# A change to a kernel

A Trainium2 kernel in raw Bass. Each change is traced through the code before it is run; then its result is given, and at the end why.

## The inputs

From the reference program:

~~~python
kernel_name = 'mk_flamingo_gated_d2_seqx_r4_ec4d10'
~~~

The reference program's inputs, by name, type and shape:

~~~text
x: float32 [4, 1024, 256]
ctx_1024: float32 [4, 77, 256]
mask_BxSxS2_bk0: bool [4, 1024, 77]
mask_1x1xSxS2_bk0: bool [1, 1, 1024, 77]
g_xattn: float32 [2]
g_ffn: float32 [2]
L0_xattn_Wq: float32 [256, 256]
L0_xattn_Wk: float32 [256, 256]
L0_xattn_Wv: float32 [256, 256]
L0_ffn_A: float32 [6, 100, 16]
L0_ffn_B: float32 [6, 16, 256]
L0_ffn_w_gate: float32 [256, 6]
L0_ffn_wt_w: float32 [256, 256]
L0_ffn_wt_b: float32 [256]
L0_ffn_wd_w: float32 [256, 256]
L0_ffn_wd_b: float32 [256]
L0_ffn_scale: float32 [1]
L1_xattn_Wv: float32 [16, 16]
L1_xattn_Wk: float32 [16, 16]
L1_xattn_Wq: float32 [16, 16]
L1_xattn_Wo: float32 [256, 256]
L1_xattn_bo: float32 [256]
L1_ffn_g_info: float32 [12, 2, 256]
L1_ffn_W_qkv: float32 [256, 768]
L1_ffn_W_proj: float32 [256, 256]
L1_ffn_b_proj: float32 [256]
~~~

## The kernel

This version passes the check below. Parts that the changes do not touch are left out, as marked.

~~~python
from contextlib import ExitStack
import numpy as np
import concourse.bass as bass
from concourse import mybir
F32 = mybir.dt.float32
BF16 = mybir.dt.bfloat16
U8 = mybir.dt.uint8
ALU = mybir.AluOpType
ACT = mybir.ActivationFunctionType
AX = mybir.AxisListType.X
B, S, C = 4, 1024, 256
KX = 77
H, D = 16, 16
E, L, R = 6, 100, 16
REG = 5
P = 128
T = B * S
NT = T // P
NC = T // 512
TB = S // P
UNITS = B * 4
# ... lines 22 to 27 left out
def build_program(nc, ins, out):
    ctx = ExitStack()
    with ctx:
        def sb(name, shape, dt=F32):
            return ctx.enter_context(nc.sbuf_tensor(name, shape, dt))
        def sem(name):
            return ctx.enter_context(nc.semaphore(name))
        X = sb("X", [P, NT, C])
        R1 = sb("R1", [P, 8192])
# ... lines 37 to 45 left out
        identF = sb("identF", [P, P])
        identB = sb("identB", [P, P], BF16)
        gates = sb("gates", [P, 4])
        small = sb("small", [P, 544])
        ps = ctx.enter_context(nc.psum_tensor("ps", [P, 4096], F32))
        def bank(i, n=1):
            return ps[:, 512 * i:512 * (i + n)]
        W = sb("W", [P, 4608])
# ... lines 54 to 73 left out
        BW = sb("BW", [P, C])
        BWt = sb("BWt", [P, 2, 97])
        wo1 = sb("wo1", [P, 2, C])
        wproj = sb("wproj", [P, 2, C])
        bo1 = sb("bo1", [P, C])
        bp2 = sb("bp2", [P, C])
        w16 = sb("w16", [P, 3, 16])
        bd = sb("bd", [P, 3, P])
        blk = sb("blk", [P, 8])
        R2f = R2[:, :]
        R3f = R3[:, :]
# ... lines 85 to 90 left out
        s_ks = sem("setup_product")
        s_ksc = sem("setup_copied")
# ... lines 93 to 120 left out
        NB16 = E * R
# ... lines 122 to 133 left out
        wtie = small[:, 288:294]
        amx = small[:, 296:328].rearrange("p (i o) -> p i o", o=1)
        asum = small[:, 328:360].rearrange("p (i o) -> p i o", o=1)
        arec = small[:, 360:392].rearrange("p (i o) -> p i o", o=1)
# ... lines 138 to 145 stand in the diff
        s_ot = sem("onehot_transposed")
# ... lines 147 to 169 left out
        K1s = R2f[0:SR1, 0:2464].bitcast(BF16).rearrange("p (h n) -> p h n", h=H)
        V1a = R2f[0:KX, 2464:4512].rearrange("p (b h d) -> p b h d", b=B, h=H)
        mb1 = R2f[0:KX, 4512:5024].bitcast(BF16)
# ... lines 173 to 179 stand in the diff
        P1 = R3f[0:KX, 0:4096].rearrange("p (u j n) -> p u j n", u=2, j=4)
        PB = R3f[:, 4096:7168].bitcast(BF16).rearrange("p (u a j n) -> p u a j n", u=2, a=3, j=2)
# ... lines 182 to 191 stand in the diff
        s_k1c = sem("ctx_keys_copied")
# ... lines 193 to 211 left out
        s_sc = sem("scores1")
# ... lines 213 to 223 stand in the diff
        s_x3 = sem("x3_added")
# ... lines 225 to 229 left out
        def half_in(m):
# ... lines 231 to 236 stand in the diff
        CR = nc.dram_tensor("class_rows", (4, B, 4, S), BF16).ap()
        XNT3 = R2[:, :].rearrange("p (j t) -> p j t", j=2)
        KT = R1[:, :].rearrange("p (j t) -> p j t", j=2)
        V2 = R3[:, :].rearrange("p (u k n) -> p u k n", u=UNITS, k=TB)
# ... lines 241 to 257 left out
        PR = W[:, 0:4096].rearrange("p (u j n) -> p u j n", u=2, j=4)
        XNf = XN[:, :, :, :].rearrange("p u i c -> p (u i c)")
        Oe2 = XNf[:, 0:1024].rearrange("p (u n) -> p u n", u=2)
        mro = XNf[0:16, 1024:1152].bitcast(BF16).rearrange("p (u n) -> p u n", u=2)
# ... lines 262 to 268 stand in the diff
        sm2 = sb("sm2", [P, 936])
# ... lines 270 to 276 left out
        Rfull = sm2[:, 152:192].rearrange("p (g r) -> p g r", g=8)
        Rsel = sm2[:, 192:197]
        rmask = sm2[:, 200:208]
        regm = sm2[:, 208:240]
        QR = sm2[:, 240:280].rearrange("p (j b r) -> p j b r", j=2, b=B)
# ... lines 282 to 292 left out
        onesb = sm2[0:1, 676:708].bitcast(BF16)
        rmx = sm2[:, 708:712]
        rnm = sm2[:, 712:716]
# ... lines 296 to 301 left out
        s_qgl = sem("q_g_loaded")
# ... lines 303 to 310 stand in the diff
        s_qs = sem("q_squared")
        s_qm = sem("q_part_m")
        s_kh = sem("k_part_h")
# ... lines 314 to 320 stand in the diff
        s_qw = [sem(f"q_parts_written{n}") for n in range(2)]
        s_kw2 = [sem(f"k_parts_written{n}") for n in range(2)]
        s_qrr = sem("register_queries_kept")
# ... lines 324 to 332 left out
        s_crl = sem("register_key_row_loaded")
        s_rq = sem("register_scores")
        s_rm = sem("register_chain")
        s_rex = sem("register_probs")
        s_rpt = sem("register_probs_transposed")
        s_rpc = sem("register_probs_copied")
        s_rv = sem("register_values")
        s_rk = sem("register_masked")
        s_rsm = sem("register_summed")
        s_rgn = sem("register_kept")
# ... lines 343 to 359 left out
        OnT2 = W[:, 0:2048].rearrange("p (u j n) -> p u j n", u=2, j=2)
        CLS_DONE = 23
        STACK2_DMAS = 14
# ... lines 363 to 376 stand in the diff
            add_tiles(2)
            PROLOGUE.append(("register transposes", b))
            add_tiles(2)
            PROLOGUE.append(("register values", b))
# ... lines 381 to 386 stand in the diff
        PLAN = [[("tile", n)] for n in range(32)]
        PLAN[2].insert(0, ("rows", 1))
        PLAN[18].insert(0, ("rows", 0))
# ... lines 390 to 421 left out
        def _(sp):
# ... lines 423 to 459 left out
            for n, p in enumerate(K_ORDER):
                sp.dma_start(K1s[16 * n:16 * n + 16],
                             KXP[p].rearrange("(h d) n -> d h n", d=D)).then_inc(s_k1s, 16)
# ... lines 463 to 466 left out
            def load_x_stack(u):
                b, hg = u // 4, u % 4
                if u >= 3:
                    sp.wait_ge(s_sc, 8 * (u - 2))
                for n, p in enumerate(Q_ORDER):
                    sp.dma_start(Xs[u % 3][16 * n:16 * n + 16],
                                 XP[p, 64 * hg:64 * hg + 64, S * b:S * b + S]
# ... lines 474 to 479 stand in the diff
                    sp.wait_ge(s_pw[0], 16 * (b + 1))
                    sp.wait_ge(s_pw[1], 16 * (b + 1))
# ... lines 482 to 492 stand in the diff
                sp.wait_ge(filled, c + 1)
                for a in range(3):
                    sp.dma_start(dst[a, rows, t].rearrange("(j p) n -> p j n", p=P),
                                 PB2[:, c % 2, a]).then_inc(written[c % 2], 16)
# ... lines 497 to 499 left out
            def load_parts(u, j):
                for dst, parts, order in ((QST[j], QP, Q_ORDER), (KST[j], KP, K_ORDER)):
                    for n, a in enumerate(order):
                        src = parts[a].rearrange("(u j d) t -> u d j t", u=UNITS, d=D)
                        sp.dma_start(dst[16 * n:16 * n + 16], src[u]).then_inc(s_stk[j], 16)
# ... lines 505 to 537 left out
            for n in range(2):
                sp.wait_ge(s_qw[n], 48 * (NC // 2))
                sp.wait_ge(s_kw2[n], 48)
# ... lines 541 to 545 left out
            for k in (2, 0, 1, 3):
                for b in range(B):
                    row = TB * (B * k + b)
# ... lines 549 to 558 stand in the diff
            sp.wait_ge(s_qp, 3 * NC)
            for n in range(2):
                sp.wait_ge(s_kw2[n], 48 * (NC // 2))
            load_parts(0, 0)
            load_max_stacks(1, 1)
            def store_row(j, half, filled, n, stored):
# ... lines 565 to 567 left out
                sp.dma_start(QST[j][MAX_ROW:MAX_ROW + 1, :, 512 * half:512 * half + 512],
                             MR[half].rearrange("(h q) n -> h (q n)", h=4).unsqueeze(0)).then_inc(s_row[half], 16)
# ... lines 570 to 592 left out
        def _(pool):
# ... lines 594 to 656 left out
            for m in range(2 * UNITS):
# ... lines 658 to 661 left out
                if m in (20, 23, 26, 29):
                    b = (m - 20) // 3
                    pool.wait_ge(s_xn, NC * 2 + 2 * b + 2)
                    xs = X[:, TB * b:TB * b + TB, :]
                    pool.tensor_tensor(xs, xs, bo1[:, :].unsqueeze(1).to_broadcast([P, TB, C]), ALU.add).then_inc(s_xb, 1)
                    pool.wait_ge(s_xb, b + 1)
            pool.memset(Rfull, 0.0).then_inc(s_c2, 1)
            pool.memset(regm, 0.0).then_inc(s_c2, 1)
            pool.memset(ones2, 1.0).then_inc(s_c2, 1)
            pool.memset(onesb, 1.0).then_inc(s_c2, 1)
            pool.wait_ge(s_c2, 4)
            for q in range(2):
                v = Rfull[64 * q:64 * q + 64]
                pool.affine_select(out=v, in_=v, compare_op=ALU.not_equal, fill=1.0, base=0,
                                   pattern=[[-REG, 8], [-1, REG]], channel_multiplier=1).then_inc(s_c2, 1)
                pool.wait_ge(s_c2, 5 + q)
            for b in range(B):
                pool.memset(regm[0:REG, TB * b:TB * b + 1], 1.0).then_inc(s_c2, 1)
# ... lines 680 to 686 stand in the diff
                pool.tensor_tensor(PB2[:, c % 2, 2], resQ[:, c % 2], PB2[:, c % 2, 1], ALU.subtract).then_inc(s_ql, 1)
                if c == 1:
                    ln_rstd(3, [B - 1])
            for c in range(NC):
                pool.wait_ge(s_km, c + 1)
                pool.tensor_tensor(PB2[:, c % 2, 2], resK, PB2[:, c % 2, 1], ALU.subtract).then_inc(s_kl, 1)
            for n in range(2):
                pool.wait_ge(s_kw2[n], 48 * (NC // 2))
# ... lines 695 to 697 left out
            for j in range(2):
                pool.memset(VST[j][:, :, :, D:D + 1], 1.0).then_inc(s_vpre, 1)
            pool.wait_ge(s_vf, NC)
            def stage_values(u, j):
                pool.tensor_copy(VST[j][:, :, :, 0:D].unsqueeze(1),
                                 V2[:, bass.ds(u, 1)].rearrange("p u k (j d) -> p u k j d", j=4)).then_inc(s_vst, 1)
# ... lines 704 to 706 left out
            pool.wait_ge(s_qp, 3 * NC)
# ... lines 708 to 718 stand in the diff
        @block.scalar
        def _(act):
            act.wait_ge(s_g, 32)
            act.activation(gates[:, :], graw, ACT.Tanh).then_inc(s_gt, 1)
            for n, (dst, i, rows, cols) in enumerate(
                    [(kT0[:, j, :], 4 + j, P, 308) for j in range(2)]
                    + [(KW0[:, j, :], 6 + j, P, 308) for j in range(2)]):
                act.wait_ge(s_ks, n + 1)
                act.copy(dst, bank(i)[0:rows, 0:cols]).then_inc(s_ksc, 1)
            for n in range(2):
                act.wait_ge(s_ks, 5 + n)
                act.copy(V0[:, 2 * n:2 * n + 2, :], bank(4 + n)[0:KX, :].rearrange("p (b n) -> p b n", b=2)).then_inc(s_ksc, 1)
# ... lines 731 to 737 left out
            for b in range(B):
                act.wait_ge(s_nb0, 3 * b + 3)
# ... lines 740 to 749 stand in the diff
            ln_copy(1, lambda c: y_copy(c - 1) if c >= 1 else None)
            y_copy(NC - 1)
            act.wait_ge(s_k1, 1)
            act.copy(k1T, bank(0, 2).rearrange("p (j n) -> p j n", j=2)[:, :, 0:308]).then_inc(s_k1c, 1)
            act.wait_ge(s_k1, 2)
            act.copy(kpart[:, 0], bank(2, 2).rearrange("p (j n) -> p j n", j=2)[:, :, 0:308]).then_inc(s_k1c, 1)
            for c in range(NC):
                act.wait_ge(s_ot, c + 1)
                act.copy(OHT[:, 512 * c:512 * c + 512], bank(4 + c % 2)[0:98, :]).then_inc(s_otc, 1)
# ... lines 759 to 804 left out
            def stage_rows1(m):
# ... lines 806 to 808 left out
# ... lines 809 to 817 stand in the diff
# ... lines 818 to 828 left out
# ... lines 829 to 839 stand in the diff
                         bank(4, 2).rearrange("p (j t) -> p j t", j=2)).then_inc(s_xt, 1)
            def copy_sums(c):
# ... lines 842 to 844 left out
                act.copy(sums, bank(0)).then_inc(s_smc, 1)
# ... lines 846 to 862 left out
            for c in range(NC):
                act.wait_ge(s_qp, NC + 2 * c + 1)
                if c >= 2:
                    act.wait_ge(s_kw2[c % 2], 48 * (c // 2))
                else:
                    act.wait_ge(s_qw[c % 2], 48 * (NC // 2))
                act.copy(PB2[:, c % 2, 0], k_pair(c).rearrange("p (j t) -> p j t", j=2)).then_inc(s_kh, 1)
                if c == 0:
                    copy_sums(NC - 1)
                act.wait_ge(s_krs, c + 1)
                act.copy(PB2[:, c % 2, 1], resK).then_inc(s_km, 1)
# ... lines 874 to 879 stand in the diff
                    act.wait_ge(s_rpt, b)
                act.activation(Pn, bank(4, 2), ACT.Exp, bias=rnm[:, b:b + 1], scale=0.25,
                               accum_out=rden[:, b:b + 1]).then_inc(s_rex, 1)
                act.wait_ge(s_rpt, b + 1)
                if b >= 1:
                    act.wait_ge(s_rv, b)
                act.copy(PnT, bank(6, 2).rearrange("p (k n) -> p k n", k=TB)).then_inc(s_rpc, 1)
            act.wait_ge(s_rv, B)
# ... lines 888 to 913 left out
            for u in range(UNITS):
# ... lines 915 to 921 stand in the diff
        @block.tensor
        def _(pe):
# ... lines 924 to 988 left out
            for j in range(2):
# ... lines 990 to 1002 stand in the diff
                    pe.wait_ge(s_yc, c - 1)
                for j in range(2):
                    mm = pe.matmul(bank(5 + c % 2)[0:NB16 + E, :], ballg[:, j, :], XNT[:, j, 512 * c:512 * c + 512],
# ... lines 1006 to 1113 left out
            def max_product1(u, qs):
                b, hg = u // 4, u % 4
# ... lines 1116 to 1137 left out
            def scores1(m):
                u, q = m // 2, m % 2
                b, hg = u // 4, u % 4
# ... lines 1141 to 1154 left out
            def values1(m):
                u = m // 2
                pe.wait_ge(s_e1, 4 * m + 4)
                if m >= 1:
                    pe.wait_ge(s_oc, m)
                for j in range(4):
# ... lines 1161 to 1173 stand in the diff
            keep_warm(4, 16)
            for m in range(2 * UNITS):
                scores1(m)
                if m >= 1:
# ... lines 1178 to 1212 stand in the diff
                pe.wait_ge(s_xn, NC * 3 + c + 1)
# ... lines 1214 to 1240 left out
            def projection(o, kind, c):
# ... lines 1242 to 1246 left out
                mm.then_inc(s_qp, 1)
            def value_projection(c):
                for i in range(4):
                    for j in range(2):
                        mm = pe.matmul(bank(6 + i // 2)[:, C * (i % 2):C * (i % 2) + C],
# ... lines 1252 to 1259 stand in the diff
                if c + 1 < NC:
# ... lines 1261 to 1271 left out
            for c in range(NC):
                if c >= 2:
                    pe.wait_ge(s_krs, c - 1)
                else:
# ... lines 1276 to 1281 stand in the diff
                    pe.wait_ge(s_qr, NC)
                else:
                    pe.wait_ge(s_vf, c)
# ... lines 1285 to 1287 left out
                if c == 3:
                    pe.wait_ge(s_sc2, 9)
                    pe.transpose(bank(0)[0:2, 0:P], mm2, identF[:, :]).then_inc(s_cp, 1)
# ... lines 1291 to 1293 left out
                if c == 5:
# ... lines 1295 to 1331 stand in the diff
                return bank(2 * ((p + 1) % 2), 2)
# ... lines 1333 to 1371 left out
            def body_pe(u, j, loads, last=False):
# ... lines 1373 to 1407 left out
                if last:
# ... lines 1409 to 1415 stand in the diff
                    register_scores(arg)
                elif what == "register transposes":
                    register_transposes(arg)
                elif what == "register values":
                    register_values(arg)
                elif what == "register sum":
# ... lines 1422 to 1427 stand in the diff
                    else:
# ... lines 1429 to 1435 left out
            pe.wait_ge(s_rgn, B)
# ... lines 1437 to 1443 left out
            for u in range(UNITS):
                body_pe(u, u % 2, (u + 1) // 2 + 1, last=u + 1 == UNITS)
            pe.wait_ge(s_avg, 1)
# ... lines 1447 to 1453 stand in the diff
                        mm = pe.transpose(bank(2 * (c % 2) + j)[:, P * i:P * i + P],
                                          On2[:, t, C * b + P * j:C * b + P * j + P], identF[:, :])
                mm.then_inc(s_onT, 1)
            transposes2(0)
            for c in range(NC):
# ... lines 1459 to 1465 stand in the diff
                    o = bank(4 + 2 * (c % 2) + i // 2)[:, C * (i % 2):C * (i % 2) + C]
# ... lines 1467 to 1469 left out
                mm.then_inc(s_wo, 1)
        @block.vector
        def _(dve):
# ... lines 1473 to 1518 left out
            def xattn0_batch(b):
# ... lines 1520 to 1524 left out
                for g in range(4):
                    dve.wait_ge(s_o0, 4 * b + g + 1)
                    xs = X[:, TB * b + 2 * g:TB * b + 2 * g + 2, :]
# ... lines 1528 to 1531 left out
            def gated_ln(c):
                dve.wait_ge(s_xn, NC + c + 1)
                xs = X[:, 4 * c:4 * c + 4, :]
# ... lines 1535 to 1600 left out
            def add_log(c):
                xs = X[:, 4 * c:4 * c + 4, :]
# ... lines 1603 to 1645 left out
            def maxima1(m, between=lambda: None):
                u, v = m // 2, slice(4 * (m % 2), 4 * (m % 2) + 4)
                if m >= 4:
                    dve.wait_ge(s_mt, m - 3)
# ... lines 1650 to 1667 stand in the diff
                n = half_in(m)
                if m + 2 < 2 * UNITS:
# ... lines 1670 to 1677 stand in the diff
            dve.wait_ge(s_bd, 5)
            dve.wait_ge(s_qgl, 16)
# ... lines 1680 to 1687 stand in the diff
                for c in (2 * b, 2 * b + 1):
                    dve.wait_ge(s_wo, c + 1)
                    dve.wait_ge(s_xb, b + 1)
                    xs = X[:, 4 * c:4 * c + 4, :]
                    dve.scalar_tensor_tensor(xs, bank(4 + 2 * (c % 2), 2).rearrange("p (i n) -> p i n", i=4),
                                             gates[:, 1:2], xs, ALU.mult, ALU.add).then_inc(s_x3, 1)
# ... lines 1694 to 1697 left out
            def aggregate3(b):
                for i in range(TB * b, TB * b + TB):
                    dve.wait_ge(s_st, NT * 3 + i + 1)
                    ins_ = dve.bn_aggr(mv[:, i, :], stats[:, i, :])
# ... lines 1702 to 1707 stand in the diff
                if b == 0:
# ... lines 1709 to 1746 left out
            def class_chain(c):
# ... lines 1748 to 1767 left out
                if c == 4:
# ... lines 1769 to 1776 left out
                    link(dve.tensor_tensor(cls[:, 1, :], tmp32, regm, ALU.add))
                    link(dve.tensor_scalar(cls[:, 0, :], cls[:, 1, :], -1.0, 1.0, ALU.mult, ALU.add))
                    link(dve.tensor_scalar(cls[:, 2, :], tmp32, -BIG, None, ALU.mult))
                    link(dve.tensor_scalar(cls[:, 3, :], cls[:, 0, :], -BIG, None, ALU.mult))
# ... lines 1781 to 1795 stand in the diff
                b, t = c // 2, 4 * (c % 2)
                for g in range(4):
                    vv = dve.tensor_copy(V2[:, 4 * b + g, t:t + 4, :],
# ... lines 1799 to 1821 stand in the diff
                dve.wait_ge(s_rc2, b + 1)
                dve.wait_ge(s_rv, b + 1)
                if b >= 1:
                    dve.wait_ge(s_rsm, b)
                for j in range(2):
                    v = slice(64 * j, 64 * j + 64)
                    dve.scalar_tensor_tensor(omk[v, j].rearrange("p (g d) -> p g d", g=8),
                                             bank(6)[v, 0:P].rearrange("p (g d) -> p g d", g=8), rrd[v, b:b + 1],
                                             rmask[v].unsqueeze(2).to_broadcast([64, 8, D]), ALU.mult,
                                             ALU.mult).then_inc(s_rk, 1)
# ... lines 1832 to 1843 left out
            def normalise2(n, o, u, half):
                O = o.rearrange("p (q j d) -> p q j d", q=4, j=4)
# ... lines 1846 to 1850 left out
                dst = On2[:, 4 * half:4 * half + 4, 64 * u:64 * u + 64].rearrange("p q (j d) -> p q j d", j=4)
# ... lines 1852 to 1884 left out
            dve.wait_ge(s_bfree, small_turn(UNITS - 1, "out", 1) + 1)
            dve.scalar_tensor_tensor(On2[0:REG, 0, :], On2[0:REG, 0, :], 0.5,
                                     regn.rearrange("p b c -> p (b c)"), ALU.mult,
# ... lines 1888 to 1894 stand in the diff
# ... lines 1895 to 1939 left out
~~~

## The check

Each version is built for the chip and then run in the instruction-level simulator with its race detector on. The run must end, and the outputs must be finite and agree with the reference within bounds. A version can fail by a data race, a semaphore race, a deadlock, NaN or inf, wrong values, a read of memory that it has not written, or a refusal by the build. The simulator fills memory that was never written with NaN and refuses most reads of bytes that still belong to an earlier tile.

## Change 1, to the kernel above

~~~diff
--- before.py
+++ after.py
@@ -138,8 +138,6 @@
         fscale = small[:, 392:393]
         s_wf = sem("ffn0_weights_loaded")
         s_fc = sem("ffn0_constants")
-        s_fs = sem("ffn0_setup_product")
-        s_fsc = sem("ffn0_setup_copied")
         s_xg = sem("gated_ln_added")
         s_gl = sem("gate_logits")
         s_gc = sem("gate_chain")
@@ -173,7 +171,7 @@
         M1u = R2f[0:KX, 5024:5280].bitcast(U8)
         I4 = R2f[0:KX, 5280:5434].bitcast(BF16)
         mrow1 = R2f[SR:SR1, 5434:5946].bitcast(BF16).rearrange("p (u n) -> p u n", u=2)
-        Oe = R2f[:, 6100:7124].rearrange("p (u n) -> p u n", u=2)
+        Oe = [R2f[:, a:a + 512] for a in (6100, 6612, 7168, 7680)]
         k1T = R5[:, 0:616].rearrange("p (j n) -> p j n", j=2)
         kr1 = R5[:, 616:1232].rearrange("p (j n) -> p j n", j=2)
         kpart = R5[:, 1232:2156].bitcast(BF16).rearrange("p (a j n) -> p a j n", a=3, j=2)
@@ -182,10 +180,10 @@
         xres = R4[:, 2048:4096].rearrange("p (u j n) -> p u j n", u=2, j=2)
         Xs = [v.bitcast(BF16).rearrange("p (j n) -> p j n", j=4)
               for v in (R4[0:SR1, 0:2048], R5[0:SR1, 0:2048], R5[0:SR1, 2048:4096])]
-        On = R1[:, :].rearrange("p (i c) -> p i c", i=NT)
-        OnT = R3f[:, 0:2048].rearrange("p (u j n) -> p u j n", u=2, j=2)
+        OT1 = R1[:, :].rearrange("p (j b t) -> p j b t", j=2, b=B)
+        Rd1 = R2f[:, 5946:6074].rearrange("p (u q n) -> p u q n", u=2, q=2)
+        Den1 = W[:, 2152:3176].rearrange("p (q n) -> p q n", q=2)
         Mn = small[:, 464:496].bitcast(BF16).rearrange("p (u q j) -> p u q j", u=2, q=8)
-        rc1 = small[:, 528:544].rearrange("p (q j) -> p q j", q=4)
         s_w1 = sem("layer1_weights_loaded")
         s_bd = sem("block_diagonals_made")
         s_k1 = sem("ctx_keys_product")
@@ -213,11 +211,13 @@
         s_e1 = sem("probs1")
         s_pv = sem("values1_product")
         s_oc = sem("out1_copied")
-        s_ot1 = sem("out1_transposed")
-        s_rc = sem("out1_recip")
-        s_on = sem("out1_normalised")
-        s_gb = sem("gated_bias")
-        s_xb = sem("bias_added")
+        s_od1 = [sem(f"out1_sorted{n}") for n in range(2)]
+        s_dd1 = [sem(f"out1_factors_moved{n}") for n in range(2)]
+        s_db1 = [sem(f"out1_factors_spread{n}") for n in range(2)]
+        s_ri1 = sem("out1_recip")
+        s_nd1 = sem("out1_divided")
+        s_gb = sem("gated_biases")
+        s_xb = sem("biases_added")
         s_onT = sem("heads_transposed")
         s_onc = sem("heads_copied")
         s_wo = sem("projected")
@@ -231,6 +231,8 @@
             return HALVES.get(m)
         def score_bank1(n):
             return bank(4 + n % 3)
+        DN1 = nc.dram_tensor("sum_rows1", (2, 2, 8, 512), F32).ap()
+        DR1 = nc.dram_tensor("sum_factors1", (2, 2, 8, 512), F32).ap()
         QP = nc.dram_tensor("q_parts", (3, B * C, S), BF16).ap()
         KP = nc.dram_tensor("k_parts", (3, B * C, S), BF16).ap()
         MR = nc.dram_tensor("max_rows", (2, 16, P), BF16).ap()
@@ -262,7 +264,7 @@
         crow = XNf[0:1, 0:2048].bitcast(BF16)
         Pn = W[:, 0:1024]
         PnT = W[:, 1024:2048].rearrange("p (k n) -> p k n", k=TB)
-        Qbd = W[:, 2048:2560].rearrange("p (b j n) -> p b j n", b=B, j=2)
+        Qbd = W[:, 2816:3328].rearrange("p (b j n) -> p b j n", b=B, j=2)
         omk = W[:, 2560:2816].rearrange("p (j n) -> p j n", j=2)
         rn2 = W[:, 2816:3328]
         dt2 = W[:, 3328:3840]
@@ -303,8 +305,6 @@
         s_qc = sem("q_g_chain")
         s_qk = sem("q_g_product")
         s_c2 = sem("class_constants")
-        s_gb2 = sem("gated_bias2")
-        s_xb2 = sem("bias2_added")
         s_qp = sem("qkv_product")
         s_qh = sem("q_part_h")
         s_qf = sem("q_copied")
@@ -314,7 +314,6 @@
         s_km = sem("k_part_m")
         s_qr = sem("q_residue")
         s_krs = sem("k_residue")
-        s_kf = sem("k_copied")
         s_vf = sem("v_copied")
         s_ql = sem("q_part_l")
         s_kl = sem("k_part_l")
@@ -363,14 +362,13 @@
         QM_ORDER, KM_ORDER, CLS_ROW, MROWS = (0, 0, 1), (0, 1, 0), 48, 50
         MSTACK_DMAS = (12 + 3 * 2 + 4 + 2)
         LEAD = 6
-        PROLOGUE, left = [("register scores", 0)], list(range(32 - LEAD))
+        PROLOGUE, left = [], list(range(32 - LEAD))
         def add_tiles(n):
             for a in left[:n]:
                 PROLOGUE.append(("tile", a))
                 if a == 15:
                     PROLOGUE.append(("rows", 0))
             del left[:n]
-        add_tiles(2)
         for b in range(B):
             if b + 1 < B:
                 PROLOGUE.append(("register scores", b + 1))
@@ -381,6 +379,7 @@
             add_tiles(1)
             PROLOGUE.append(("register sum", b))
             add_tiles(1)
+        add_tiles(2)
         assert not left
         SHIFT = 2
         ORDER = [(n + SHIFT) % 16 for n in range(16)]
@@ -474,6 +473,42 @@
                                  .rearrange("(j d) t -> d j t", d=D)).then_inc(s_xs[u % 3], 16)
             write_parts(0)
             write_parts(1)
+            def sort_out1(m):
+                u, q = m // 2, m % 2
+                b, rows, j = u // 4, 64 * (u % 2), u // 2 % 2
+                sp.wait_ge(s_oc, m + 1)
+                for h in range(4):
+                    v = slice(rows + 16 * h, rows + 16 * h + 16)
+                    sp.dma_start(OT1[v, j, b, 512 * q:512 * q + 512],
+                                 Oe[m % 4][32 * h:32 * h + 16, :]).then_inc(s_od1[q], 16)
+                sp.dma_start(DN1[u // 2 % 2, q, 4 * (u % 2):4 * (u % 2) + 4],
+                             Oe[m % 4][16:P:32, :]).then_inc(s_od1[q], 16)
+            def load_sums1(k):
+                for q in range(2):
+                    sp.wait_ge(s_od1[q], 80 * (2 * k + 2))
+                    sp.dma_start(Rd1[:, k % 2, q, :],
+                                 DN1[k % 2, q].rearrange("g (a n) -> (g a) n", a=16)).then_inc(s_dd1[q], 16)
+            def store_factors1(k):
+                for q in range(2):
+                    sp.wait_ge(s_ri1, 2 * k + q + 1)
+                    sp.dma_start(DR1[k % 2, q].rearrange("g (a n) -> (g a) n", a=16),
+                                 Rd1[:, k % 2, q, :]).then_inc(s_dd1[q], 16)
+            def spread_factors1(k):
+                for q in range(2):
+                    sp.wait_ge(s_dd1[q], 32 * k + 32 + (16 if k == UNITS // 2 - 2 else 0))
+                    if k >= 1:
+                        sp.wait_ge(s_nd1, 2 * (k - 1) + q + 1)
+                    sp.dma_start(Den1[:, q, :], DR1[k % 2, q].unsqueeze(1).to_broadcast([8, 16, 512])
+                                 ).then_inc(s_db1[q], 16)
+            def store_sums1(u):
+                for m in (2 * u, 2 * u + 1):
+                    sort_out1(m)
+                if u >= 3 and u % 2 == 1:
+                    store_factors1((u - 3) // 2)
+                if u >= 4 and u % 2 == 0:
+                    spread_factors1((u - 4) // 2)
+                if u >= 2 and u % 2 == 0:
+                    load_sums1((u - 2) // 2)
             for u in range(UNITS):
                 b = u // 4
                 if u % 4 == 0:
@@ -482,11 +517,19 @@
                 load_x_stack(u)
                 for c in WRITES.get(u, ()):
                     write_parts(c)
+                if u >= 3:
+                    store_sums1(u - 3)
             sp.wait_ge(s_ksc, 6)
             sp.wait_ge(s_ks, 6)
             sp.dma_start(wqkv, ins["wqkv"].rearrange("(j p) n -> p j n", p=P)).then_inc(s_wq3, 16)
             sp.dma_start(qgc, ins["g_info"][0, 0].rearrange("(j p) -> p j", p=P),
                          allow_slow_non_contiguous=True).then_inc(s_qgl, 16)
+            for u in range(UNITS - 3, UNITS):
+                store_sums1(u)
+            load_sums1(UNITS // 2 - 1)
+            spread_factors1(UNITS // 2 - 2)
+            store_factors1(UNITS // 2 - 1)
+            spread_factors1(UNITS // 2 - 1)
             def write_qk(dst, c, filled, written):
                 rows = slice(C * (c // 2), C * (c // 2) + C)
                 t = slice(512 * (c % 2), 512 * (c % 2) + 512)
@@ -549,10 +592,10 @@
                     sp.dma_start(CR[k, b].rearrange("g (i n) -> i g n", n=P),
                                  clsT[row:row + TB].unsqueeze(1).to_broadcast([TB, 4, P])
                                  ).then_inc(s_clw if k != 2 else s_clw2, 16)
-            write_qk(KP, 6, s_kl, s_kw2)
             sp.wait_ge(s_clw2, 16 * B)
             sp.dma_start(crow.rearrange("p (b t) -> p b t", b=B),
                          CR[2, :, 0, :].unsqueeze(0)).then_inc(s_crl, 16)
+            write_qk(KP, 6, s_kl, s_kw2)
             sp.wait_ge(s_clw, 16 * 3 * B)
             load_max_class_rows(0, 0)
             write_qk(KP, 7, s_kl, s_kw2)
@@ -680,7 +723,7 @@
             pool.wait_ge(s_qk, 1)
             pool.wait_ge(s_qc, 3)
             pool.tensor_tensor(qgn, qgn, mhalf[:, 0:2], ALU.pow).then_inc(s_qc, 1)
-            pool.tensor_scalar(bp2[:, :], bp2[:, :], gates[:, 3:4], None, ALU.mult).then_inc(s_gb2, 1)
+            pool.tensor_scalar(bp2[:, :], bp2[:, :], gates[:, 3:4], None, ALU.mult).then_inc(s_gb, 1)
             ln_rstd(3, range(B - 1))
             for c in range(NC):
                 pool.wait_ge(s_qm, c + 1)
@@ -708,11 +751,11 @@
             for j in range(2):
                 pool.memset(KST[j][NEG_ROW:MAX_ROW + 1], 1.0).then_inc(s_one, 1)
                 pool.wait_ge(s_one, j + 1)
-            pool.wait_ge(s_gb2, 1)
+            pool.wait_ge(s_gb, 2)
             pool.wait_ge(s_xn, 4 * NC)
             for b in range(B):
                 xs = X[:, TB * b:TB * b + TB, :]
-                pool.tensor_tensor(xs, xs, bp2[:, :].unsqueeze(1).to_broadcast([P, TB, C]), ALU.add).then_inc(s_xb2, 1)
+                pool.tensor_tensor(xs, xs, bp2[:, :].unsqueeze(1).to_broadcast([P, TB, C]), ALU.add).then_inc(s_xb, 1)
             for u in range(UNITS - 2):
                 pool.wait_ge(s_pv2, 2 + 16 * (u + 1))
                 stage_values(u + 2, u % 2)
@@ -740,10 +783,10 @@
                 act.activation(P0[:, b, :], bank(4 + 2 * (b % 2), 2)[0:KX, :], ACT.Exp, bias=nb0[:, b:b + 1],
                                scale=1.0 / 16, accum_out=den0[:, b:b + 1]).then_inc(s_e0, 1)
             for j in range(2):
-                act.wait_ge(s_fs, j + 1)
-                act.copy(BWt[:, j, 0:NB16], bank(4 + j)[:, 0:NB16]).then_inc(s_fsc, 1)
-            act.wait_ge(s_fs, 3)
-            act.copy(BW[0:97, :], bank(6)[0:97, 0:C]).then_inc(s_fsc, 1)
+                act.wait_ge(s_ks, 6 + j + 1)
+                act.copy(BWt[:, j, 0:NB16], bank(4 + j)[:, 0:NB16]).then_inc(s_ksc, 1)
+            act.wait_ge(s_ks, 6 + 3)
+            act.copy(BW[0:97, :], bank(6)[0:97, 0:C]).then_inc(s_ksc, 1)
             def y_copy(c):
                 act.wait_ge(s_y, c + 1)
                 act.copy(yg[:, 512 * c:512 * c + 512], bank(5 + c % 2)[0:NB16 + E, :]).then_inc(s_yc, 1)
@@ -809,9 +852,9 @@
                 act.copy(mrow1[:, m % 2], bank(2)[SR:SR1, :]).then_inc(s_mrs, 1)
             def copy_out1(m):
                 act.wait_ge(s_pv, m + 1)
-                if m >= 2:
-                    act.wait_ge(s_ot1, m - 1)
-                act.copy(Oe[:, m % 2], bank(7)).then_inc(s_oc, 1)
+                if m >= 4:
+                    act.wait_ge(s_od1[m % 2], 80 * (m // 2 - 1))
+                act.copy(Oe[m % 4], bank(7)).then_inc(s_oc, 1)
             stage_rows1(0)
             stage_rows1(1)
             for m in range(2 * UNITS):
@@ -829,11 +872,6 @@
                 if m + 2 < 2 * UNITS:
                     stage_rows1(m + 2)
             copy_out1(2 * UNITS - 1)
-            for c in range(NC):
-                act.wait_ge(s_onT, c + 1)
-                if c >= 2:
-                    act.wait_ge(s_wo, c - 1)
-                act.copy(OnT[:, c % 2], bank(2 * (c % 2), 2).rearrange("p (j t) -> p j t", j=2)).then_inc(s_onc, 1)
             def transpose_copy(c):
                 act.wait_ge(s_tr, NC * 4 + c + 1)
                 act.copy(XNT3[:, :, 512 * c:512 * c + 512],
@@ -874,6 +912,7 @@
                 if c == 1:
                     act.wait_ge(s_smk, 2 * NC)
                     act.activation(rn2, rn2, ACT.Sqrt).then_inc(s_rp, 1)
+                    act.preload_act_table_set("natural_log_exp_and_others")
             for b in range(B):
                 act.wait_ge(s_rm, 2 * b + 2)
                 if b >= 1:
@@ -915,7 +954,7 @@
                 body_act(u, last=u + 1 == UNITS)
             for c in range(NC):
                 n = NC + c
-                act.wait_ge(s_onT, n + 1)
+                act.wait_ge(s_onT, c + 1)
                 if c >= 2:
                     act.wait_ge(s_wo, n - 1)
                 act.copy(OnT2[:, c % 2], bank(2 * (c % 2), 2).rearrange("p (j t) -> p j t", j=2)).then_inc(s_onc, 1)
@@ -990,13 +1029,13 @@
                 for i in range(2):
                     mm = pe.matmul(bank(4 + j)[:, 0:NB16], wtT[:, i, P * j:P * j + P], ballT[:, i, :],
                                    start=(i == 0), stop=(i == 1))
-                mm.then_inc(s_fs, 1)
-            pe.wait_ge(s_fsc, 2)
+                mm.then_inc(s_ks, 1)
+            pe.wait_ge(s_ksc, 8)
             for j in range(2):
                 mm = pe.matmul(bank(6)[0:97, 0:C], BWt[:, j, :], wdT[:, j, :], start=(j == 0), stop=(j == 1))
-            mm.then_inc(s_fs, 1)
+            mm.then_inc(s_ks, 1)
             pe.wait_ge(s_x1, 4 * B)
-            pe.wait_ge(s_fsc, 3)
+            pe.wait_ge(s_ksc, 9)
             def y_and_gates(c):
                 pe.wait_ge(s_xt, NC + c + 1)
                 if c >= 2:
@@ -1161,13 +1200,6 @@
                     mm = pe.matmul(bank(7)[32 * j:32 * j + 32, :], V1a[:, u // 4, 4 * (u % 4) + j, :],
                                    P1[:, m % 2, j, :], start=True, stop=True)
                 mm.then_inc(s_pv, 1)
-            def out_transposes1(m):
-                pe.wait_ge(s_oc, m + 1)
-                if m >= 1:
-                    pe.wait_ge(s_on, m)
-                for i in range(4):
-                    mm = pe.transpose(bank(3)[:, P * i:P * i + P], Oe[:, m % 2, P * i:P * i + P], identF[:, :])
-                mm.then_inc(s_ot1, 1)
             for q in range(2):
                 max_product1(0, range(4 * q, 4 * q + 4))
                 max_transposes1(q)
@@ -1178,35 +1210,21 @@
                     values1(m - 1)
                 if m + 2 < 2 * UNITS:
                     max_transposes1(m + 2)
-                if m >= 2:
-                    out_transposes1(m - 2)
             values1(2 * UNITS - 1)
-            out_transposes1(2 * UNITS - 2)
-            out_transposes1(2 * UNITS - 1)
-            def transposes1(c):
-                if c >= 2:
-                    pe.wait_ge(s_onc, c - 1)
-                for j in range(2):
-                    for i in range(4):
-                        mm = pe.transpose(bank(2 * (c % 2) + j)[:, P * i:P * i + P],
-                                          On[:, 4 * c + i, P * j:P * j + P], identF[:, :])
-                mm.then_inc(s_onT, 1)
-            pe.wait_ge(s_on, 2 * UNITS)
-            transposes1(0)
             pe.wait_ge(s_qc, 2)
             pe.matmul(bank(6)[:, 0:2], BBm, qg2, start=True, stop=True).then_inc(s_qk, 1)
             for c in range(NC):
-                if c + 1 < NC:
-                    transposes1(c + 1)
-                pe.wait_ge(s_onc, c + 1)
+                b, q = c // 2, c % 2
+                pe.wait_ge(s_nd1, 4 * b + 3 + q)
                 if c == 1:
                     pe.wait_ge(s_qc, 3)
+                    pe.wait_ge(s_oc, 2 * UNITS)
                 if c >= 2:
                     pe.wait_ge(s_x3, c - 1)
                 for i in range(4):
                     o = bank(4 + 2 * (c % 2) + i // 2)[:, C * (i % 2):C * (i % 2) + C]
                     for j in range(2):
-                        mm = pe.matmul(o, OnT[:, c % 2, j, P * i:P * i + P], wo1[:, j, :],
+                        mm = pe.matmul(o, OT1[:, j, b, 512 * q + P * i:512 * q + P * i + P], wo1[:, j, :],
                                        start=(i % 2 == 0 and j == 0), stop=(j == 1), skip_group_check=True)
                 mm.then_inc(s_wo, 1)
             def transposes3(c):
@@ -1252,8 +1270,39 @@
                                        XNT3[:, j, 512 * c + P * i:512 * c + P * i + P], wqkv[:, j, 2 * C:3 * C],
                                        start=(i % 2 == 0 and j == 0), stop=(j == 1), skip_group_check=True)
                 mm.then_inc(s_qp, 1)
+            def register_scores(b):
+                if b >= 1:
+                    pe.wait_ge(s_rex, b)
+                for q in range(2):
+                    t = slice(S * b + 512 * q, S * b + 512 * q + 512)
+                    for j in range(2):
+                        o = bank(4 + q)[64 * j:64 * j + 64, :]
+                        pe.matmul(o, Qbd[:, b, j, :], KT[:, j, t], start=True, stop=False)
+                        mm = pe.matmul(o, onesb, crow[:, t], start=False, stop=True)
+                mm.then_inc(s_rq, 1)
+            def register_transposes(b):
+                pe.wait_ge(s_rex, b + 1)
+                if b >= 1:
+                    pe.wait_ge(s_rgn, b)
+                else:
+                    pe.wait_ge(s_vf, NC)
+                for k in range(TB):
+                    mm = pe.transpose(bank(6 + k // 4)[:, P * (k % 4):P * (k % 4) + P], Pn[:, P * k:P * k + P],
+                                      identF[:, :])
+                mm.then_inc(s_rpt, 1)
+            def register_values(b):
+                pe.wait_ge(s_rpc, b + 1)
+                for j in range(2):
+                    for k in range(TB):
+                        mm = pe.matmul(bank(6)[64 * j:64 * j + 64, 0:P], PnT[:, k, 64 * j:64 * j + 64],
+                                       V2[:, 4 * b + 2 * j:4 * b + 2 * j + 2, k, :],
+                                       start=(k == 0), stop=(k == TB - 1))
+                mm.then_inc(s_rv, 1)
+            def register_sum(b):
+                pe.wait_ge(s_rk, 2 * b + 2)
+                pe.matmul(bank(7)[0:REG, 0:C], Rsel, omk.rearrange("p j n -> p (j n)"),
+                          start=True, stop=True).then_inc(s_rsm, 1)
             transposes3(0)
-            pe.wait_ge(s_onc, NC)
             pe.wait_ge(s_wq3, 16)
             pe.wait_ge(s_qc, 7)
             for c in range(NC):
@@ -1276,6 +1325,11 @@
                     pe.wait_ge(s_xt, NC * 3)
                     pe.wait_ge(s_qr, NC - 1)
                 projection(k_pair(c), 1, c)
+                if c == NC - 1:
+                    pe.wait_ge(s_krs, NC - 1)
+                    pe.wait_ge(s_qrr, B + 3)
+                    pe.wait_ge(s_crl, 16)
+                    register_scores(0)
                 if c == 0:
                     sim_transposes(NC - 2)
                     sim_products(NC - 1)
@@ -1295,37 +1349,6 @@
                     pe.wait_ge(s_sc2, CLS_DONE - 1)
                     pe.transpose(bank(0)[:, 0:P], cls.rearrange("p k i -> p (k i)"), identF[:, :]).then_inc(s_cp, 1)
             pe.wait_ge(s_sc2, CLS_DONE)
-            pe.wait_ge(s_crl, 16)
-            def register_scores(b):
-                if b >= 1:
-                    pe.wait_ge(s_rex, b)
-                for q in range(2):
-                    t = slice(S * b + 512 * q, S * b + 512 * q + 512)
-                    for j in range(2):
-                        o = bank(4 + q)[64 * j:64 * j + 64, :]
-                        pe.matmul(o, Qbd[:, b, j, :], KT[:, j, t], start=True, stop=False)
-                        mm = pe.matmul(o, onesb, crow[:, t], start=False, stop=True)
-                mm.then_inc(s_rq, 1)
-            def register_transposes(b):
-                pe.wait_ge(s_rex, b + 1)
-                if b >= 1:
-                    pe.wait_ge(s_rgn, b)
-                for k in range(TB):
-                    mm = pe.transpose(bank(6 + k // 4)[:, P * (k % 4):P * (k % 4) + P], Pn[:, P * k:P * k + P],
-                                      identF[:, :])
-                mm.then_inc(s_rpt, 1)
-            def register_values(b):
-                pe.wait_ge(s_rpc, b + 1)
-                for j in range(2):
-                    for k in range(TB):
-                        mm = pe.matmul(bank(6)[64 * j:64 * j + 64, 0:P], PnT[:, k, 64 * j:64 * j + 64],
-                                       V2[:, 4 * b + 2 * j:4 * b + 2 * j + 2, k, :],
-                                       start=(k == 0), stop=(k == TB - 1))
-                mm.then_inc(s_rv, 1)
-            def register_sum(b):
-                pe.wait_ge(s_rk, 2 * b + 2)
-                pe.matmul(bank(7)[0:REG, 0:C], Rsel, omk.rearrange("p j n -> p (j n)"),
-                          start=True, stop=True).then_inc(s_rsm, 1)
             def take_pair(p):
                 if p >= 2:
                     pe.wait_ge(s_tfree, p - 1)
@@ -1409,7 +1432,6 @@
                     values2(u, 15, j)
                     turns(plan[32])
             pe.sem_inc(s_pv2, 2)
-            pe.wait_ge(s_qrr, B + 3)
             n = 0
             for what, arg in PROLOGUE:
                 if what == "register scores":
@@ -1422,6 +1444,7 @@
                     register_sum(arg)
                 else:
                     if n == 0:
+                        pe.wait_ge(s_krs, NC)
                         pe.wait_ge(s_mst[0], 16 * MSTACK_DMAS)
                     if what == "tile":
                         max_tile(n, arg, 0)
@@ -1447,7 +1470,7 @@
             def transposes2(c):
                 n = NC + c
                 if c >= 2:
-                    pe.wait_ge(s_onc, n - 1)
+                    pe.wait_ge(s_onc, c - 1)
                 for j in range(2):
                     for i in range(4):
                         b, t = c // 2, 4 * (c % 2) + i
@@ -1459,7 +1482,7 @@
                 n = NC + c
                 if c + 1 < NC:
                     transposes2(c + 1)
-                pe.wait_ge(s_onc, n + 1)
+                pe.wait_ge(s_onc, c + 1)
                 if c >= 2:
                     pe.wait_ge(s_x3, n - 1)
                 for i in range(4):
@@ -1650,18 +1673,14 @@
                 reduce1(u, range(v.start, v.start + 2))
                 between()
                 reduce1(u, range(v.start + 2, v.stop))
-            def normalise1(m):
-                u, q = m // 2, m % 2
-                b, hg = u // 4, u % 4
-                O = bank(3).rearrange("p (q j d) -> p q j d", q=4, j=4)
-                dve.wait_ge(s_ot1, m + 1)
-                if m >= 1:
-                    dve.wait_ge(s_on, m)
-                dve.reciprocal(rc1, O[:, :, :, D]).then_inc(s_rc, 1)
-                dve.wait_ge(s_rc, m + 1)
-                dst = On[:, TB * b + 4 * q:TB * b + 4 * q + 4, 64 * hg:64 * hg + 64]
-                dve.tensor_tensor(dst.rearrange("p q (j d) -> p q j d", j=4), O[:, :, :, 0:D],
-                                  rc1.unsqueeze(3).to_broadcast([P, 4, 4, D]), ALU.mult).then_inc(s_on, 1)
+            def invert_sums1(k):
+                for q in range(2):
+                    dve.wait_ge(s_dd1[q], 32 * k + 16)
+                    dve.reciprocal(Rd1[:, k % 2, q, :], Rd1[:, k % 2, q, :]).then_inc(s_ri1, 1)
+            def divide_pair1(k, q):
+                dve.wait_ge(s_db1[q], 16 * (k + 1))
+                o = OT1[:, k % 2, k // 2, 512 * q:512 * q + 512]
+                dve.tensor_tensor(o, o, Den1[:, q, :], ALU.mult).then_inc(s_nd1, 1)
             maxima1(0)
             maxima1(1)
             for m in range(2 * UNITS):
@@ -1670,8 +1689,10 @@
                     maxima1(m + 2, lambda: residue(n, bank(2)) if n is not None else None)
                 if m in CHUNKS:
                     ln_chunks(2, [CHUNKS[m]], lambda c: None)
-                if m >= 2:
-                    normalise1(m - 2)
+                if m >= 9 and m % 4 == 1:
+                    invert_sums1((m - 9) // 4)
+                if m >= 13 and m % 4 in (1, 2):
+                    divide_pair1((m - 13) // 4, m % 4 - 1)
             dve.memset(blk32, 0.0).then_inc(s_bd, 1)
             dve.wait_ge(s_bd, 4)
             dve.tensor_copy(blk32[:, 0:8], blk[:, :]).then_inc(s_bd, 1)
@@ -1680,8 +1701,9 @@
             dve.tensor_tensor(qg2, qgc, qgc, ALU.mult).then_inc(s_qc, 1)
             dve.tensor_copy(BBm.rearrange("p (g d) -> p g d", g=8),
                             blk[:, :].unsqueeze(2).to_broadcast([P, 8, 16])).then_inc(s_qc, 1)
-            normalise1(2 * UNITS - 2)
-            normalise1(2 * UNITS - 1)
+            for q in range(2):
+                divide_pair1(UNITS // 2 - 3, q)
+            invert_sums1(UNITS // 2 - 2)
             dve.wait_ge(s_qk, 1)
             dve.tensor_copy(qgn, bank(6)[:, 0:2]).then_inc(s_qc, 1)
             def x3_batch(b):
@@ -1702,6 +1724,13 @@
                 ins_.then_inc(s_ag, 1)
             for b in range(B):
                 x3_batch(b)
+                if b == 0:
+                    invert_sums1(UNITS // 2 - 1)
+                    for q in range(2):
+                        divide_pair1(UNITS // 2 - 2, q)
+                if b == 1:
+                    for q in range(2):
+                        divide_pair1(UNITS // 2 - 1, q)
                 if b + 1 < B:
                     stats3(range(TB * b, TB * b + TB))
                     aggregate3(b)
@@ -1781,15 +1810,33 @@
                 if c == 5:
                     dve.wait_ge(s_cp, 3)
                     link(dve.tensor_copy(clsT, bank(0)[:, 0:P]))
+            def register_operands():
+                dve.memset(W[:, 2560:3328], 0.0).then_inc(s_qrr, 1)
+                dve.wait_ge(s_qrr, B + 1)
+                for j in range(2):
+                    dve.tensor_tensor(Qbd[:, :, j, 0:8 * REG].rearrange("p b (g r) -> p b g r", g=8),
+                                      QR[:, j].unsqueeze(2).to_broadcast([P, B, 8, REG]),
+                                      blk[:, :].unsqueeze(1).unsqueeze(3).to_broadcast([P, B, 8, REG]),
+                                      ALU.mult).then_inc(s_qrr, 1)
+                dve.tensor_reduce(rmask, Rfull, AX, ALU.add).then_inc(s_c2, 1)
+                dve.tensor_reduce(Rsel, Rfull.rearrange("p g r -> p r g"), AX, ALU.add).then_inc(s_c2, 1)
+                dve.wait_ge(s_c2, 8 + B)
+            def register_maximum(b):
+                dve.wait_ge(s_rq, b + 1)
+                dve.tensor_reduce(rmx[:, b:b + 1], bank(4, 2), AX, ALU.max).then_inc(s_rm, 1)
+                dve.wait_ge(s_rm, 2 * b + 1)
+                dve.tensor_scalar(rnm[:, b:b + 1], rmx[:, b:b + 1], -0.25, None, ALU.mult).then_inc(s_rm, 1)
             for c in range(NC):
                 k = k_pair(c).rearrange("p (j t) -> p j t", j=2)
                 dve.wait_ge(s_kh, c + 1)
-                dve.tensor_copy(KT[:, :, 512 * c:512 * c + 512], k).then_inc(s_kf, 1)
+                dve.tensor_copy(KT[:, :, 512 * c:512 * c + 512], k)
                 if c >= 1:
                     dve.wait_ge(s_kl, c)
                 else:
                     dve.wait_ge(s_sim, NC)
                 dve.tensor_tensor(resK, k, PB2[:, c % 2, 0], ALU.subtract).then_inc(s_krs, 1)
+                if c == NC - 1:
+                    register_maximum(0)
                 dve.wait_ge(s_qp, NC + 2 * c + 2)
                 if c == 0:
                     dve.wait_ge(s_ql, NC)
@@ -1799,23 +1846,9 @@
                                          bank(6, 2).rearrange("p (i n) -> p i n", i=4)[:, :, 64 * g:64 * g + 64])
                 vv.then_inc(s_vf, 1)
                 class_chain(c)
+                if c == 5:
+                    register_operands()
             assert ch[0] == CLS_DONE
-            dve.wait_ge(s_qp, 3 * NC)
-            dve.memset(W[:, 2048:2816], 0.0).then_inc(s_qrr, 1)
-            dve.wait_ge(s_qrr, B + 1)
-            for j in range(2):
-                dve.tensor_tensor(Qbd[:, :, j, 0:8 * REG].rearrange("p b (g r) -> p b g r", g=8),
-                                  QR[:, j].unsqueeze(2).to_broadcast([P, B, 8, REG]),
-                                  blk[:, :].unsqueeze(1).unsqueeze(3).to_broadcast([P, B, 8, REG]),
-                                  ALU.mult).then_inc(s_qrr, 1)
-            dve.tensor_reduce(rmask, Rfull, AX, ALU.add).then_inc(s_c2, 1)
-            dve.tensor_reduce(Rsel, Rfull.rearrange("p g r -> p r g"), AX, ALU.add).then_inc(s_c2, 1)
-            dve.wait_ge(s_c2, 8 + B)
-            def register_maximum(b):
-                dve.wait_ge(s_rq, b + 1)
-                dve.tensor_reduce(rmx[:, b:b + 1], bank(4, 2), AX, ALU.max).then_inc(s_rm, 1)
-                dve.wait_ge(s_rm, 2 * b + 1)
-                dve.tensor_scalar(rnm[:, b:b + 1], rmx[:, b:b + 1], -0.25, None, ALU.mult).then_inc(s_rm, 1)
             def register_masked(b):
                 dve.wait_ge(s_rex, b + 1)
                 dve.reciprocal(rrd[:, b:b + 1], rden[:, b:b + 1]).then_inc(s_rc2, 1)
@@ -1888,7 +1921,7 @@
                                      ALU.add).then_inc(s_avg, 1)
             for c in range(NC):
                 dve.wait_ge(s_wo, NC + c + 1)
-                dve.wait_ge(s_xb2, c // 2 + 1)
+                dve.wait_ge(s_xb, B + c // 2 + 1)
                 xs = X[:, 4 * c:4 * c + 4, :]
                 dve.scalar_tensor_tensor(xs, bank(4 + 2 * (c % 2), 2).rearrange("p (i n) -> p i n", i=4),
                                          gates[:, 3:4], xs, ALU.mult, ALU.add).then_inc(s_x3, 1)
~~~

### Trace

1. The hunks in order.
 - `s_fs`/`s_fsc` are folded into `s_ks`/`s_ksc`.
 - `Oe` becomes four 512-column slots of R2 (6100, 6612, 7168, 7680).
 - `On`, `OnT` and `rc1` go. `OT1` (R1), `Rd1` (R2 5946:6074) and `Den1` (W 2152:3176) come.
 - New semaphores: `s_od1[2]`, `s_dd1[2]`, `s_db1[2]`, `s_ri1`, `s_nd1`. New DRAM: `DN1`, `DR1`. `Qbd` moves to W 2816:3328.
 - `s_gb2`, `s_xb2` and `s_kf` go. PROLOGUE loses register score 0.
 - SP gains sorting, loading, storing and spreading. The `crow` load moves before `write_qk(KP, 6)`.
 - ACT: `copy_out1` waits on `s_od1`; the head copies go; a table preload comes.
 - PE: the out transposes go. The output projection reads `OT1`. The register functions move up, and score 0 runs at the last c.
 - DVE: `invert_sums1` and `divide_pair1` replace `normalise1`; `register_operands` runs after c == 5.

2. Merged counters. `s_ks` had 6 increments and gains 3. ACT waits for 7, 8 and 9, and PE waits `s_ksc` 8 and 9 against 6 + 2 + 1. These agree. `s_xb` gets 4 from bo1 and 4 from bp2; DVE waits `B + c // 2 + 1`, 5 to 8. `s_gb` reaches 2 with the bp2 product, and Pool waits for 2. `s_onc` and `s_onT` now start at zero in the last stage, matching `c + 1` and `c - 1`.

3. Shapes and places. `Rd1` has 2·2·32 = 128 columns from 5946, right after `mrow1` ends at 5946 and before `Oe` at 6100. The slots end at 7124 and 8192. One row set of `DN1`, 8×512, is viewed as 128×32. `OT1` for u = 5 is rows 64.., j = 0, b = 1, where `divide_pair1(2)` uses k%2 = 0, k//2 = 1. This agrees. Each output wait `4b+3+q` is the increment of divide (k = 2b+1, q), number 2k+q+1. This agrees.

4. Can the new chain deadlock? `invert_sums1(0)` runs at DVE m = 9. Load 0 is issued in `store_sums1(2)`, at SP trip u = 5, whose x stack needs `s_sc` 24, units 0 to 2. `store_factors1(0)` at trip 6 needs that inversion; the x stack issued after it, at trip 7, serves m = 14. Spread 1 at trip 9 needs divide 0 at DVE m = 13 and 14, while the next stack, 10, serves m = 20. At the tail, inversion 6 precedes `x3_batch(0)`. Inversion 7 and divide 6 follow it. Divide 7 follows batch 1, and batch 3 is the first that needs `s_nd1` 15 and 16. No cycle appears.

5. `s_dd1[q]` by hand: load 0 → 16, store 0 → 32, spread 0 waits 32, load 1 → 48, store 1 → 64. Each store is issued only after the inversion that waited for its load, and each later load only after a spread waited for the previous store. At the tail, load 6 → 208, store 6 → 224, load 7 → 240. Here two DMAs may be in flight, and spread 6 waits 192 + 32 + 16 = 240, everything issued. Inversion 7 waits 32·7 + 16 = 240, also everything. Store 7 → 256 and spread 7 waits 256. No partial count is relied on here.

6. `s_db1[q]`: spread k+1 waits `s_nd1` 2k+q+1, after divide k waited `s_db1[q]` 16(k+1). One DMA is in flight per semaphore. This also protects `Den1`, and `DR1[k % 2]` before store k+2. `DN1[k % 2]` is rewritten by unit 2k+4 after store k waited `s_ri1`, hence after load k landed.

7. `s_od1[q]` by hand. Each `sort_out1(m)` starts four copies and one row store, 5·16 = 80, on `s_od1[m % 2]`. For q = 0, m = 0, 2, 4 bring the issued total to 80, 160 and 240. In `store_sums1(2)` the order is `sort_out1(4)`, `sort_out1(5)`, then `load_sums1(0)` with `sp.wait_ge(s_od1[q], 80 * (2 * k + 2))` = 160. So 240 is issued when 160 is waited for. Is m = 2 known to have landed before m = 4 starts?

8. The gates of `sort_out1(4)` are `s_oc` ≥ 5 and what SP passed before. `copy_out1(4)` waits `s_od1[0]` ≥ 80·(2−1) = 80, which asks only for m = 0 while m = 2 may already be issued. None of SP's own earlier waits is on `s_od1[0]` ≥ 160. `store_factors1` starts only at u = 3. So the five transfers of m = 2 and the five of m = 4 can be in flight together on one semaphore.

9. Does a single SP queue make that safe? The Trainium skill's DMA page says completion is not FIFO per issuing engine: each DMA runs on up to 16 engines that finish independently, and with two in flight sharing a semaphore, the later one's early completions can fill the earlier one's count. The copies span 16 partitions and the row store 8 (its slowest dimension divides into 8 engines, with 16−8 = 8 written at once by the sequencer). The row store of m = 4 can thus add 8 before any of its data lands. So 160 can be reached while `DN1` rows of m = 2 are still missing. `load_sums1(0)` then reads them.

10. The same holds on ACT. For m = 6, `copy_out1(6)` waits `s_od1[0]` ≥ 160 for m = 2 to free `Oe[2]`. `sort_out1(4)` needs only `s_oc` ≥ 5, already given, so its increments also count toward 160. `Oe[2]` may be overwritten while the DMA of m = 2 reads it. In a middle trip, m = 16: wait 560 for m = 12, with m = 14 adding up to 640. The last loads differ: `load_sums1(7)` waits 80·16 = 1280, all that is issued, which is exact.

11. Remaining places. `KT` loses its increment, but no removed line waited on `s_kf`. PE waits `s_krs` 7 before score 0, which reads columns of c = 0 and 1; the DRAIN alone would not show them, but the increment it waits for is on a DVE compute instruction issued after those copies and so covers them (several later DVE instructions and their waits lie between as well). `Qbd` now overlies `rn2`; the last use of `rn2` is in lines left out. `XNT3` overwrites `Oe` and `Rd1` only after PE passed `s_nd1` 16, which follows every sort, load and store. `crow` is loaded after `s_clw2` 16·B, the full count. V2 readers wait `s_vf` NC.

12. Weighing. Values may well be right in a run where DMAs complete in order, but steps 7 to 10 show waits on `s_od1[0]` and `s_od1[1]` that increments of different units can meet, from the first `load_sums1` or `copy_out1(4)` on. Every other printed DMA pair keeps one batch in flight per semaphore or waits for the full total. The data races on `Oe` and `DN1` are consequences of this. A semaphore race is the forecast; a checker that orders one queue's completions would let it through.

Verdict before the run: it fails with a semaphore race (chance of passing: 32 in 100).

### Result

The version failed with a semaphore race.

~~~text
SemaphoreRace: Activation (I-2158) waits for semaphore $180 out1_sorted0 >= 80, which can be met by SP (I-152) (incremented it to 16), SP (I-153) (incremented it to 32), SP (I-154) (incremented it to 48), SP (I-155) (incremented it to 64), SP (I-156) (incremented it to 80) and also by SP (I-173) (incremented it to 96), SP (I-174) (incremented it to 112), SP (I-175) (incremented it to 128), SP (I-176) (incremented it to 144), SP (I-177) (incremented it to 160): on hardware the wait may pass after either.
~~~

## Trying a fix

Steps 7, 8 and 10 found it. The message's wait for 80 is `copy_out1(4)`; I-152 to I-156 are likely m = 0, I-173 to I-177 m = 2. Step 9 miscounts: the row store has four rows. `sort_out1` must confirm its predecessor landed, covering `load_sums1` too.

~~~diff
--- before.py
+++ after.py
@@ -478,4 +478,6 @@
                 b, rows, j = u // 4, 64 * (u % 2), u // 2 % 2
                 sp.wait_ge(s_oc, m + 1)
+                if m >= 2:
+                    sp.wait_ge(s_od1[m % 2], 80 * (m // 2))
                 for h in range(4):
                     v = slice(rows + 16 * h, rows + 16 * h + 16)
~~~

Each batch now starts after every earlier increment on its semaphore, so increments beyond what `copy_out1` or `load_sums1` counts are ordered after the counted ones. The new wait asks only for transfers SP already issued, so it closes no cycle, and it needs no extra semaphore. What remains is places resting on left-out lines: the new `Oe` slots, early DMA writes into `OT1`, and `Qbd` over `rn2`, any of which the first message could have hidden. Chance of passing: 66 in 100.

The patched version passed the check.

The patched version passed in the simulator and was not run on a chip. The patch cures the fault for both readers of `s_od1`, `copy_out1` and `load_sums1`, without a further semaphore. It gives up the overlap of batch m with batch m − 2 on SP. The worries of the try about the `Oe` slots, `OT1` and `Qbd` rested on left-out lines, and the check raised none of them.

## Why change 1 failed

The rule that decides the case is on the Trainium skill's DMA page: a DMA's engines finish independently, completion is not FIFO per issuing engine, and two DMAs in flight on one semaphore can let a wait pass early. A run on a chip could go wrong: `Oe[0]` overwritten while still being read, or `DN1` read before its rows landed. Before the change PE consumed `Oe`, and `copy_out1` waited on `s_ot1`, a compute count.

The trace in hindsight. The forecast was right, and steps 7 to 10 decided it. Step 7 started from `load_sums1(0)` at 160; the wait reported is that of `copy_out1(4)` at 80, which step 8 read.

Step 9 is false in a detail: the row store reads `Oe[m % 4][16:P:32, :]`, partitions 16, 48, 80 and 112, so it spans 4 and not 8. By the skill page's rule it uses 4 engines and the sequencer writes 16 − 4 = 12 at once, so the early count is 12 and not 8. The conclusion of step 9 stands.

Step 11's remarks on `rn2` and on the "later DVE instructions and their waits" rested partly on left-out lines. The result settles the last doubt of step 12: for these transfers the checker did not take SP's order of issue as the order of completion. The patched version adds only the wait in `sort_out1`, so its pass bears out the counts of steps 5 and 6 as well.

To carry over. When a change lets several DMA batches add to one semaphore, check for each wait on it that every increment it does not count is ordered after the wait or after the increments it counts. Starting a batch only after the previous batch's full total gives that, and a wait for all that can have been issued, as on `s_dd1` at the tail, has no such increment. A wait on the producer of the source data does not by itself give that order.
